# A change to a kernel

A Trainium2 kernel in raw Bass. Each change is traced through the code before it is run; then its result is given, and at the end why.

## The inputs

From the reference program:

~~~python
kernel_name = 'mk_pixart_resid_d1_seqx_r8_116e7c'
~~~

The reference program's inputs, by name, type and shape:

~~~text
x: float32 [8, 128, 256]
ctx_2048: float32 [8, 128, 256]
itok_B_779_1933: int32 [8]
L0_ffn_Wg: float32 [256, 8]
L0_ffn_W1: float32 [8, 256, 352]
L0_ffn_W3: float32 [8, 256, 352]
L0_ffn_W2: float32 [8, 352, 256]
L0_ffn_sw1: float32 [256, 352]
L0_ffn_sw3: float32 [256, 352]
L0_ffn_sw2: float32 [352, 256]
~~~

## The kernel

This version passes the check below. Parts that the changes do not touch are left out, as marked.

~~~python
from contextlib import ExitStack
import concourse.bass as bass
import numpy as np
from concourse import mybir
F32 = mybir.dt.float32
F32R = mybir.dt.float32r
BF16 = mybir.dt.bfloat16
I32 = mybir.dt.int32
U32 = mybir.dt.uint32
ALU = mybir.AluOpType
ACT = mybir.ActivationFunctionType
AX_X = mybir.AxisListType.X
P = 128
B, D = 8, 256
H, HD = 8, 16
NH = B * H
NG = NH // 4
E, C, F = 8, 128, 352
DC = D // P
FC = 3
FL = F - 2 * P
SCALE = 1.0 / (64 ** 0.5 * float(np.log(20)))
EPS = 1e-5
HEADS = (0, 2, 5, 7, 1, 3, 4, 6)
ROWS = 32
NS = 3
NPT = 3
LAG = 7
FIRST = 12
IDLE_TURNS = 50
UNREAD = {0: 6, 2: 4, 4: 4, 6: 3, 7: 2, 8: 2, 9: 2}
TURNS = NH // 2
CHUNKS = ((0, 1), (1, 2), (2, 4), (4, 6), (6, B))
EAGER = 2
LATE = {2: 1, 3: 7, 4: 14}
IDENT, TRI, ECOL, NUMBER = 0, P, 2 * P, 2 * P + B * E
OWN, SHIFT = NUMBER + B, NUMBER + B + 2
CONST_COLS = SHIFT + 2
WG = E
S1, S3, S2 = 0, DC * (F + WG), DC * (F + WG) + DC * F
SCOLS = S2 + FC * D
W1, W3, W2 = 0, DC * F, 2 * DC * F
WCOLS = W2 + FC * D
UP_HALVES = ((W1, W3), (W3, W2))
NW = 5
DW = D + 2
NO_TOKEN = 4 * B * P
LOADS = ((0, 1), (1, 2), (2, 4), (4, E))
END = TURNS + LAG
def turns(offset, *last):
    return [4 * b + offset for b in range(B - len(last))] + [END + n for n in last]
WEIGH = [(2 * m + LAG + 3, 2 * m + LAG + 4) for m in range(NG)]
OUT_COPY, OUT_TURN, OUT_SCALE = turns(LAG + 6, 3), turns(LAG + 7, 4), turns(LAG + 7, 5)
OUT_BACK, OUT_ADD, STATS = turns(LAG + 8, 6), turns(LAG + 8, 7), turns(LAG + 8, 7)
TRSTD, TNORM = turns(LAG + 9, 8), turns(LAG + 9, 9)
TTURN, THI, TLOW = turns(LAG + 10, 10), turns(LAG + 10, 11), turns(LAG + 10, 12)
TAIL = END + 3
SHARED_SPLIT = 14
SHARED_PIECES = [(n * SCOLS // 6, (n + 1) * SCOLS // 6) for n in range(6)]
VALUES = [b + 1 for b in range(B)]
MROW = [4 * b + 4 for b in range(B)]
X_USERS = sorted((t, kind, b) for kind, of in (("maxima", MROW), ("output", OUT_TURN), ("back", OUT_BACK),
                                               ("tokens", TTURN)) for b, t in enumerate(of))
ROUTE = ("lmax", "ldif", "cand", "first", "oh", "cum", "pos", "past", "slot", "idx", "rec", "lsum", "ltwo",
         "gate")
ROUTED = ((0, 3), (3, 6), (6, B))
def routed(part, step):
    return part * len(ROUTE) + ROUTE.index(step) + 1
def constants():
    c = np.zeros((P, CONST_COLS), np.float32)
    r = np.arange(P)
    c[r, IDENT + r] = 1.0
    c[:, TRI:TRI + P] = r[:, None] <= r[None, :]
    c[:, ECOL:NUMBER] = np.tile(E - np.arange(E), B)[None, :]
    c[:, NUMBER:OWN] = P * np.arange(B)[None, :] + r[:, None]
    for half in range(2):
        c[:, OWN + half] = r // HD % 2 == half
        c[:, SHIFT + half] = r % ROWS == HD * (1 - half)
    return c
def block_kernel(nc, x, ctx_in, lens, wg, w1, w3, w2, sw1, sw3, sw2, consts, out):
    with ExitStack() as es:
        def sb(name, shape, dt):
            return es.enter_context(nc.sbuf_tensor(name, shape, dt))
        def sem(name):
            return es.enter_context(nc.semaphore(name))
        xd_dram = nc.dram_tensor("expert_rows", [E * C, DW], F32, kind="Internal").ap()
        out_rows = out.rearrange("b p d -> (b p) d")
        cst = sb("cst", [P, CONST_COLS], F32)
        trib = sb("trib", [P, P], BF16)
        onesb = sb("onesb", [P, P], BF16)
        xs = sb("xs", [P, B, D], F32)
        cs = sb("cs", [P, B, D], F32)
        rk = sb("rk", [P, B, DW], F32)
        qz = sb("qz", [P, B, 2, D], F32)
        kz = sb("kz", [P, B, 2, D], F32)
        vext = sb("vext", [P, B, 2, H, 2 * HD], F32)
        st = sb("st", [P, B, 6], F32)
# ... lines 98 to 100 left out
        rs = sb("rs", [P, B, 2], F32)
        mrs = sb("mrs", [P, B, 2], F32)
        leni = sb("leni", [P, B], I32)
        lenf = sb("lenf", [P, B], F32)
        lnlen = sb("lnlen", [P, B], F32)
        lnown = sb("lnown", [P, B, 2], F32)
        epst = sb("epst", [P, 1], F32)
        nm = sb("nm", [P, 2, 2, H], F32)
        mrow = sb("mrow", [H, 2, D], F32)
        rinv = sb("rinv", [P, 2, 2 * H], F32)
        att = sb("att", [P, 2, 2, P], F32)
        st2 = sb("st2", [P, B, 6], F32)
        mv2 = sb("mv2", [P, B, 2], F32)
        lnv2 = sb("lnv2", [P, B], F32)
        rstd2 = sb("rstd2", [P, B], F32)
        mrs2 = sb("mrs2", [P, B], F32)
        x2 = rk
        xhi = sb("xhi", [P, B, DC, P], F32R)
        xlo = sb("xlo", [P, B, DC, P], F32R)
# ... lines 120 to 151 left out
        with ExitStack() as attention:
            pt = attention.enter_context(nc.sbuf_tensor("pt", [P, NPT, 4, 2 * D], F32))
            osum = attention.enter_context(nc.sbuf_tensor("osum", [P, 2, 2 * D], F32))
# ... lines 155 to 161 left out
        bank = [es.enter_context(nc.psum_tensor(f"bank{i}", [P, 512], F32)) for i in range(8)]
        mx_bank, sc_bank, O, X = bank[0:NS], bank[NS:2 * NS], bank[6], bank[7]
        turned_out, back = X[:].rearrange("p (u h e) -> p u h e", u=2, h=H), X[:, 0:D]
# ... lines 165 to 178 left out
        cst_copied, len_f, len_ln, len_own = sem("cst_copied"), sem("len_f"), sem("len_ln"), sem("len_own")
        k_eager, k_made, q_eager, q_made = (sem(s) for s in ("k_eager", "k_made", "q_eager", "q_made"))
        q_stats, q_mv, q_ln, q_rstd, q_rs, q_shift = (
            sem(s) for s in ("q_stats", "q_mv", "q_ln", "q_rstd", "q_rs", "q_shift"))
        v_turned, v_copied = sem("v_turned"), sem("v_copied")
        scored, maxed = sem("scored"), sem("maxed")
        nm_turned, nm_row = sem("nm_turned"), sem("nm_row")
        shifted, exped, valued = sem("shifted"), sem("exped"), sem("valued")
        o_copied, o_turned, inverted, scaled, o_back, added = (
            sem(s) for s in ("o_copied", "o_turned", "inverted", "scaled", "o_back", "added"))
        x_stats, x_mv, x_ln, x_rstd, x_shift, x2_made = (
            sem(s) for s in ("x_stats", "x_mv", "x_ln", "x_rstd", "x_shift", "x2_made"))
        x_turned, x_hi, x_lo = sem("x_turned"), sem("x_hi"), sem("x_lo")
        s_hi, s_lo = sem("s_hi"), sem("s_lo")
        up_done, silu_done, lg_copied, h_made = (sem(s) for s in ("up_done", "silu_done", "lg_copied", "h_made"))
        route, route_tanh, pos_done = sem("route"), sem("route_tanh"), sem("pos_done")
        h_turned, h_hi, h_lo, down_done, shared_added = (
            sem(s) for s in ("h_turned", "h_hi", "h_lo", "down_done", "shared_added"))
        ew_hi, ew_lo, ew_lo_pool = sem("ew_hi"), sem("ew_lo"), sem("ew_lo_pool")
        xe_turned, xe_hi, xe_lo, eh_turned, eh_copied, e_up, e_silu, e_h, e_down, e_out = (
            sem(s) for s in ("xe_turned", "xe_hi", "xe_lo", "eh_turned", "eh_copied", "e_up", "e_silu", "e_h",
                             "e_down", "e_out"))
        block = es.enter_context(nc.Block())
        def ring_pass(n, size):
            return n // size + 1
        chunk_of = [next(i for i, (a, z) in enumerate(CHUNKS) if a <= b < z) for b in range(B)]
        @block.sync
        def _(sp):
            def load_chunk(dst, src, i, done):
                a, z = CHUNKS[i]
                sp.dma_start(dst[:, a:z, :], src[a:z].rearrange("b p d -> p b d")).then_inc(done[i], 16)
            def load_maxima(b):
                sp.wait_ge(nm_row, b + 1)
                for half in range(2):
                    sp.dma_start(qz[HD * (1 - half):P:ROWS, b, half, :],
                                 mrow[4 * half:4 * half + 4, b % 2, :]).then_inc(ld_m[b % 2], 16)
            def load_expert(e):
                n = e % NW
                if e == 0:
                    sp.wait_ge(s_lo, len(SHARED_PIECES))
                if NW <= e < NW + 2:
                    sp.wait_ge(ew_lo_pool, 2 * (e - NW + 1))
                if e == NW + 2:
                    sp.wait_ge(ew_lo, 2)
                t = wts[n]
                sp.dma_start(t[:, W1:W3].rearrange("p (c f) -> p c f", c=DC),
                             w1[e].rearrange("(c p) f -> p c f", p=P)).then_inc(ld_w[n], 16)
                sp.dma_start(t[:, W3:W2].rearrange("p (c f) -> p c f", c=DC),
                             w3[e].rearrange("(c p) f -> p c f", p=P)).then_inc(ld_w[n], 16)
                if e >= NW:
                    sp.wait_ge(e_down, e - NW + 1)
                sp.dma_start(t[:, W2:W2 + 2 * D].rearrange("p (c d) -> p c d", c=2),
                             w2[e, 0:2 * P].rearrange("(c p) d -> p c d", p=P)).then_inc(ld_w[n], 16)
                sp.dma_start(t[0:FL, W2 + 2 * D:WCOLS], w2[e, 2 * P:F]).then_inc(ld_w[n], 16)
            load_chunk(xs, x, 0, ld_x)
            sp.dma_start(cst[:], consts).then_inc(ld_cst, 16)
            sp.dma_start(leni[:], bass.AP(tensor=lens.tensor, offset=lens.offset,
                                          ap=[[0, P], [1, B]])).then_inc(ld_len, 16)
            for i in range(1, len(CHUNKS)):
                load_chunk(xs, x, i, ld_x)
                if i >= EAGER:
                    load_chunk(cs, ctx_in, i, ld_ctx)
            s1 = sraw[:, S1:S3].rearrange("p (c f) -> p c f", c=DC)
            sp.dma_start(s1[:, :, 0:F], sw1.rearrange("(c p) f -> p c f", p=P)).then_inc(ld_shared, 16)
            sp.dma_start(s1[:, :, F:], wg.rearrange("(c p) f -> p c f", p=P)).then_inc(ld_shared, 16)
            sp.dma_start(sraw[:, S3:S2].rearrange("p (c f) -> p c f", c=DC),
                         sw3.rearrange("(c p) f -> p c f", p=P)).then_inc(ld_shared, 16)
            sp.dma_start(sraw[:, S2:S2 + 2 * D].rearrange("p (c d) -> p c d", c=2),
                         sw2[0:2 * P].rearrange("(c p) d -> p c d", p=P)).then_inc(ld_shared, 16)
            sp.wait_ge(pad_set, 1)
            sp.dma_start(sraw[0:FL, S2 + 2 * D:], sw2[2 * P:F]).then_inc(ld_shared, 16)
            for b in range(B):
                load_maxima(b)
                if b + 1 < NW:
                    load_expert(b + 1)
                if b + 1 == NW:
                    sp.wait_ge(empty_set, 2)
                    sp.dma_start(xd_dram.rearrange("(n p) d -> p n d", p=P),
                                 zero[:].unsqueeze(1).broadcast_to([P, E, DW])).then_inc(xd_zeroed, 16)
            load_expert(0)
            sp.wait_ge(xd_sent, 16 * B)
            xd = xd_dram.rearrange("(n p) d -> p n d", p=P)
            for i, (a, z) in enumerate(LOADS):
                sp.dma_start(xe[:, a:z, :], xd[:, a:z, :]).then_inc(ld_xe[i], 16)
            for b in range(B):
                sp.wait_ge(shared_added, b + 1)
                sp.dma_start(out[b], xs[:, b, :]).then_inc(base_stored, 16)
            for e in range(NW, E):
                load_expert(e)
        @block.gpsimd
        def _(pool):
            nc.gpsimd.memset(epst[:], EPS).then_inc(eps_set, 1)
            nc.gpsimd.memset(onesb[:], 1.0).then_inc(ones_set, 1)
            nc.gpsimd.memset(vext[:, :, :, :, HD:], 1.0).then_inc(ones_set, 1)
            def queries(b, half):
                pool.wait_ge(q_shift, chunk_of[b] + 1)
                nc.gpsimd.tensor_scalar(qz[:, b, half, :], xs[:, b, :], rs[:, b, half:half + 1],
                                        mrs[:, b, half:half + 1], ALU.mult, ALU.add).then_inc(q_made, 1)
            def keys(b):
                a, z = CHUNKS[chunk_of[b]]
                pool.wait_ge(ld_ctx[chunk_of[b]], 16)
                for half in range(2):
                    nc.gpsimd.tensor_scalar(kz[:, b, half, :], cs[:, b, :], cst[:, OWN + half:OWN + half + 1],
                                            cst[:, SHIFT + half:SHIFT + half + 1], ALU.mult,
                                            ALU.add).then_inc(k_made, 1)
            pool.wait_ge(ones_set, 2)
            nc.gpsimd.memset(zero[:], 0.0).then_inc(empty_set, 1)
            pool.wait_ge(empty_set, 1)
            nc.gpsimd.memset(zero[:, D:D + 1].bitcast(U32), NO_TOKEN).then_inc(empty_set, 1)
            pool.wait_ge(empty_set, 2)
            nc.gpsimd.memset(sraw[FL:P, S2 + 2 * D:], 0.0).then_inc(pad_set, 1)
            pool.wait_ge(pad_set, 1)
            pool.wait_ge(ld_cst, 16)
            for b in range(EAGER):
                queries(b, 1)
            def token_norm(b):
                pool.wait_ge(x_rstd, b + 1)
                nc.gpsimd.tensor_tensor(mrs2[:, b:b + 1], mv2[:, b, 0:1], rstd2[:, b:b + 1],
                                        ALU.mult).then_inc(x_shift, 1)
                pool.wait_ge(x_shift, b + 1)
                nc.gpsimd.tensor_scalar(x2[:, b, 0:D], xs[:, b, :], rstd2[:, b:b + 1], mrs2[:, b:b + 1],
                                        ALU.mult, ALU.subtract).then_inc(x2_made, 1)
            def split_shared(i):
                a, z = SHARED_PIECES[i]
                pool.wait_ge(ld_shared, 16 * 5)
                nc.gpsimd.tensor_copy(shi[:, a:z], sraw[:, a:z]).then_inc(s_hi, 1)
                pool.wait_ge(s_hi, i + 1)
                nc.gpsimd.tensor_tensor(slo[:, a:z], sraw[:, a:z], shi[:, a:z].bitcast(F32),
                                        ALU.subtract).then_inc(s_lo, 1)
            for t in range(TAIL):
                for i, begin in LATE.items():
                    if t == begin:
                        for b in range(*CHUNKS[i]):
                            keys(b)
                    if t == begin + 1:
                        for b in range(*CHUNKS[i]):
                            queries(b, 0)
                            queries(b, 1)
                if t in TNORM[:B - 2]:
                    token_norm(TNORM.index(t))
                i, rest = divmod(t - SHARED_SPLIT, 3)
                if rest == 0 and 0 <= i < len(SHARED_PIECES):
                    split_shared(i)
            def send_rows(part):
                a, z = ROUTED[part]
                pool.wait_ge(xd_zeroed, 16)
                pool.wait_ge(x2_made, z)
                pool.wait_ge(numbered, 1)
                pool.wait_ge(route, routed(part, "gate"))
                for b in range(a, z):
                    nc.gpsimd.indirect_dma_start(
                        xd_dram, bass.IndirectOffsetOnAxis(ap=idx_s[:, b:b + 1], axis=0), x2[:, b, :], None,
                        bounds_check=E * C - 1, oob_is_err=False).then_inc(xd_sent, 16)
            def expert_low(e, k):
                a, z = UP_HALVES[k]
                pool.wait_ge(ew_hi, 2 * e + k + 1)
                nc.gpsimd.tensor_tensor(elo[e][:, a:z], wts[e][:, a:z], ehi[e][:, a:z].bitcast(F32),
                                        ALU.subtract).then_inc(ew_lo_pool, 1)
# ... lines 337 to 343 left out
            def number(e):
                return bass.IndirectOffsetOnAxis(ap=xe[:, e, D:D + 1].bitcast(U32), axis=0)
            pool.wait_ge(base_stored, 16 * B)
            for i, (a, z) in enumerate(LOADS):
                pool.wait_ge(ld_xe[i], 16)
                for e in range(a, z):
                    nc.gpsimd.indirect_dma_start(
                        res[:, e, :], None, out_rows, number(e),
                        bounds_check=B * P - 1, oob_is_err=False).then_inc(gathered[e], 16)
            for e in range(E):
                pool.wait_ge(gathered[e], 16)
            for e in range(E):
                pool.wait_ge(e_out, e + 1)
                nc.gpsimd.indirect_dma_start(
                    out_rows, number(e), res[:, e, :], None,
                    bounds_check=B * P - 1, oob_is_err=False).then_inc(out_sent, 16)
            pool.wait_ge(out_sent, 16 * E)
        @block.vector
        def _(dve):
            def query_stats(i):
                a, z = CHUNKS[i]
                dve.wait_ge(ld_x[i], 16)
                for b in range(a, z):
                    nc.vector.bn_stats(st[:, b, :], xs[:, b, :]).then_inc(q_stats, 1)
                for b in range(a, z):
                    dve.wait_ge(q_stats, b + 1)
                    nc.vector.bn_aggr(mv[:, b, :], st[:, b, :]).then_inc(q_mv, 1)
            def query_scales(i):
                a, z = CHUNKS[i]
                wide = [P, z - a, 2]
                dve.wait_ge(q_rstd, i + 1)
                dve.wait_ge(len_own, 1)
                nc.vector.scalar_tensor_tensor(rs[:, a:z, :], rstd[:, a:z].unsqueeze(2).broadcast_to(wide), SCALE,
                                               lnown[:, a:z, :], ALU.mult, ALU.mult).then_inc(q_rs, 1)
                dve.wait_ge(q_rs, i + 1)
                nc.vector.scalar_tensor_tensor(mrs[:, a:z, :], mv[:, a:z, 0:1].broadcast_to(wide), -1.0,
                                               rs[:, a:z, :], ALU.mult, ALU.mult).then_inc(q_shift, 1)
            def eager_queries(b):
                dve.wait_ge(q_rs, chunk_of[b] + 1)
                nc.vector.tensor_scalar(qz[:, b, 0, :], xs[:, b, :], mv[:, b, 0:1], rs[:, b, 0:1],
                                        ALU.subtract, ALU.mult).then_inc(q_eager, 1)
            query_stats(0)
            dve.wait_ge(ld_len, 16)
# ... lines 387 to 389 left out
            nc.vector.tensor_tensor(lnown[:], lnlen[:].unsqueeze(2).broadcast_to([P, B, 2]),
                                    cst[:, OWN:OWN + 2].unsqueeze(1).broadcast_to([P, B, 2]),
                                    ALU.mult).then_inc(len_own, 1)
            for b in range(EAGER):
                query_scales(b)
# ... lines 395 to 399 left out
            def maximum(n):
                b, i = divmod(n, H)
                h = HEADS[i]
                dve.wait_ge(scored, n + 1)
                if i == 0 and b >= 2:
                    dve.wait_ge(nm_turned, b - 1)
                place = 4 * (h % 2) + h // 2
                scores_bank = bank[n % (2 * NS) if n < FIRST else n % NS]
                nc.vector.tensor_reduce(nm[:, b % 2, :, place], scores_bank[:].rearrange("p (u c) -> p u c", u=2),
                                        AX_X, ALU.max, negate=True).then_inc(maxed, 1)
            def scale_output(b):
                n = b % 2
                dve.wait_ge(o_turned, b + 1)
                nc.vector.reciprocal(rinv[:, n, :].rearrange("p (u h) -> p u h", u=2),
                                     turned_out[:, :, :, HD]).then_inc(inverted, 1)
                dve.wait_ge(inverted, b + 1)
                if b >= 2:
                    dve.wait_ge(o_back, b - 1)
                nc.vector.tensor_tensor(
                    att[:, n].rearrange("p u (h d) -> p u h d", h=H),
                    turned_out[:, :, :, 0:HD],
                    rinv[:, n, :].rearrange("p (u h) -> p u h", u=2).unsqueeze(3).broadcast_to([P, 2, H, HD]),
                    ALU.mult).then_inc(scaled, 1)
            def add_attention(b):
                dve.wait_ge(o_back, b + 1)
                nc.vector.tensor_tensor(xs[:, b, :], back, xs[:, b, :], ALU.add).then_inc(added, 1)
            def token_stats(b):
                dve.wait_ge(added, b + 1)
                nc.vector.bn_stats(st2[:, b, :], xs[:, b, :]).then_inc(x_stats, 1)
                dve.wait_ge(x_stats, b + 1)
                nc.vector.bn_aggr(mv2[:, b, :], st2[:, b, :]).then_inc(x_mv, 1)
            def token_norm(b):
                dve.wait_ge(x_rstd, b + 1)
                nc.vector.tensor_scalar(x2[:, b, 0:D], xs[:, b, :], mv2[:, b, 0:1], rstd2[:, b:b + 1],
                                        ALU.subtract, ALU.mult).then_inc(x2_made, 1)
            def low_tokens(b):
                dve.wait_ge(x_hi, b + 1)
                nc.vector.tensor_tensor(xlo[:, b].rearrange("p c t -> p (c t)"), X[:, 0:D],
                                        xhi[:, b].rearrange("p c t -> p (c t)").bitcast(F32),
                                        ALU.subtract).then_inc(x_lo, 1)
            def choose(part):
                a, z = ROUTED[part]
# ... lines 442 to 448 left out
                nc.vector.scalar_tensor_tensor(
                    cand[:, a:z, :].rearrange("p b e -> p (b e)"), ldif[:, a:z, :].rearrange("p b e -> p (b e)"), 0.0,
                    cst[:, ECOL + E * a:ECOL + E * z], ALU.is_ge, ALU.mult).then_inc(route, 1)
                dve.wait_ge(route, routed(part, "cand"))
                nc.vector.tensor_reduce(first[:, a:z], cand[:, a:z, :], AX_X, ALU.max).then_inc(route, 1)
# ... lines 454 to 456 left out
            def find_rows(part):
                a, z = ROUTED[part]
                dve.wait_ge(pos_done, part + 1)
                nc.vector.tensor_tensor(cum[:, a:z, :], counts[:, E * a:E * z].rearrange("p (b e) -> p b e", e=E),
                                        oh[:, a:z, :], ALU.mult).then_inc(route, 1)
                dve.wait_ge(route, routed(part, "cum"))
                nc.vector.tensor_reduce(pos[:, a:z], cum[:, a:z, :], AX_X, ALU.add).then_inc(route, 1)
                dve.wait_ge(route, routed(part, "pos"))
                nc.vector.tensor_scalar(past[:, a:z], pos[:, a:z], float(C), float(2 * E * C), ALU.is_gt,
                                        ALU.mult).then_inc(route, 1)
                nc.vector.scalar_tensor_tensor(slot[:, a:z], first[:, a:z], -float(C), pos[:, a:z], ALU.mult,
                                               ALU.add).then_inc(route, 1)
                dve.wait_ge(route, routed(part, "slot"))
                nc.vector.scalar_tensor_tensor(idx_s[:, a:z], slot[:, a:z], float(E * C - 1), past[:, a:z], ALU.add,
                                               ALU.add).then_inc(route, 1)
            def weigh_tokens(part):
                a, z = ROUTED[part]
                dve.wait_ge(route_tanh, 2 * part + 2)
                nc.vector.reciprocal(lrec[:, a:z, :], lden[:, a:z, :]).then_inc(route, 1)
                dve.wait_ge(route, routed(part, "rec"))
                nc.vector.tensor_reduce(lsum[:, a:z], lrec[:, a:z, :], AX_X, ALU.add).then_inc(route, 1)
                dve.wait_ge(route, routed(part, "lsum"))
                nc.vector.tensor_scalar(gate[:, a:z], lsum[:, a:z], 2.0, -float(E), ALU.mult, ALU.add).then_inc(route, 1)
                dve.wait_ge(route, routed(part, "ltwo"))
                nc.vector.reciprocal(x2[:, a:z, D + 1:DW], gate[:, a:z].unsqueeze(2)).then_inc(route, 1)
            def shared_hidden(b):
                dve.wait_ge(silu_done, b + 1)
                nc.vector.tensor_tensor(hs[:, b, 0:F], u3_bank[b % 3][:, 0:F], sig[:, b % 2, :],
                                        ALU.mult).then_inc(h_made, 1)
            for t in range(TAIL):
                if t < TURNS:
                    maximum(2 * t)
                    maximum(2 * t + 1)
                for i, begin in LATE.items():
                    if t == begin:
                        query_stats(i)
                    if t == begin + 1:
                        query_scales(i)
                for when, work in ((OUT_SCALE, scale_output), (OUT_ADD, add_attention), (STATS, token_stats),
                                     (TNORM[B - 2:], token_norm), (TLOW, low_tokens)):
                    if t in when:
                        work(when.index(t) + (B - 2 if work is token_norm else 0))
                if t == END + 1:
                    dve.wait_ge(shifted, NH)
                    nc.vector.memset(hs[:, :, F:], 0.0).then_inc(hpad_set, 1)
                    nc.vector.memset(he[:, :, F:], 0.0).then_inc(hpad_set, 1)
            def shared_low(b):
                dve.wait_ge(h_hi, b + 1)
                nc.vector.tensor_tensor(hTlo[:, b % 2], ht_bank[b % 2][:, 0:FC * P], hThi[:, b % 2].bitcast(F32),
                                        ALU.subtract).then_inc(h_lo, 1)
            def shared_add(b):
                dve.wait_ge(down_done, b + 1)
                nc.vector.tensor_tensor(xs[:, b, :], y_bank[b % 2][:, 0:D], xs[:, b, :],
                                        ALU.add).then_inc(shared_added, 1)
            def expert_low(e, k):
                a, z = UP_HALVES[k]
                dve.wait_ge(ew_hi, 2 * e + k + 1)
                nc.vector.tensor_tensor(elo[e % 4][:, a:z], wts[e % NW][:, a:z], ehi[e % 4][:, a:z].bitcast(F32),
                                        ALU.subtract).then_inc(ew_lo, 1)
            def rows_low(e):
                dve.wait_ge(xe_hi, e + 1)
                if e >= 2:
                    dve.wait_ge(e_up, e - 1)
                rows_bank = ht_bank[e] if e < 2 else y_bank[e % 2]
                nc.vector.tensor_tensor(rlo[:, e % 2], rows_bank[:, 0:D], rhi[:, e % 2].bitcast(F32),
                                        ALU.subtract).then_inc(xe_lo, 1)
            def expert_hidden(e):
                dve.wait_ge(e_silu, e + 1)
                if e >= 2:
                    dve.wait_ge(eh_turned, e - 1)
                nc.vector.tensor_tensor(he[:, e % 2, 0:F], u3_bank[e % 2][:, 0:F], sig[:, e % 2, :],
                                        ALU.mult).then_inc(e_h, 1)
            def expert_out(e):
                dve.wait_ge(gathered[e], 16)
                dve.wait_ge(e_down, e + 1)
                nc.vector.scalar_tensor_tensor(res[:, e, :], y_bank[(e + 1) % 2][:, 0:D], xe[:, e, D + 1:DW],
                                               res[:, e, :], ALU.mult, ALU.add).then_inc(e_out, 1)
            scale_output(B - 1)
            add_attention(B - 1)
# ... lines 536 to 575 left out
        def _(act):
# ... lines 577 to 580 left out
            def eager_keys(b):
                act.wait_ge(ld_ctx[b], 16)
                act.wait_ge(ld_cst, 16)
                for half in range(2):
                    nc.scalar.activation(kz[:, b, half, :], cs[:, b, :], ACT.Identity,
                                         scale=cst[:, OWN + half:OWN + half + 1],
                                         bias=cst[:, SHIFT + half:SHIFT + half + 1]).then_inc(k_eager, 1)
            def query_rstd(i):
                a, z = CHUNKS[i]
                act.wait_ge(q_mv, z)
                nc.scalar.activation(lnv[:, a:z], mv[:, a:z, 1], ACT.Ln, bias=epst[:, 0:1]).then_inc(q_ln, 1)
                act.wait_ge(q_ln, i + 1)
                nc.scalar.activation(rstd[:, a:z], lnv[:, a:z], ACT.Exp, scale=-0.5).then_inc(q_rstd, 1)
            def values(b):
                act.wait_ge(v_turned, b + 1)
                if b == 0:
                    act.wait_ge(ones_set, 2)
                nc.scalar.copy(vext[:, b, :, :, 0:HD],
                               O[:, 0:2 * P].rearrange("p (c h d) -> p c h d", c=2,
                                                                     h=H)).then_inc(v_copied, 1)
# ... lines 601 to 605 left out
            def maxima_rows(b):
                act.wait_ge(nm_turned, b + 1)
                if b >= 2:
                    act.wait_ge(ld_m[b % 2], 32 * (b // 2))
                nc.scalar.copy(mrow[:, b % 2, :], X[0:H, 0:D]).then_inc(nm_row, 1)
            def exponentials(n):
                g = n // 4
                act.wait_ge(shifted, n + 1)
                if g >= NPT:
                    act.wait_ge(valued, g - NPT + 1)
                nc.scalar.activation(pt[:, g % NPT, n % 4, :], sc_bank[n % NS][:], ACT.Exp).then_inc(exped, 1)
            def copy_output(b):
                act.wait_ge(valued, 2 * b + 2)
                if b >= 2:
                    act.wait_ge(o_turned, b - 1)
                nc.scalar.copy(osum[:, b % 2, :], O[:]).then_inc(o_copied, 1)
            def token_rstd(b):
                act.wait_ge(x_mv, b + 1)
                nc.scalar.activation(lnv2[:, b:b + 1], mv2[:, b, 1:2], ACT.Ln, bias=epst[:, 0:1]).then_inc(x_ln, 1)
                act.wait_ge(x_ln, b + 1)
                nc.scalar.activation(rstd2[:, b:b + 1], lnv2[:, b:b + 1], ACT.Exp, scale=-0.5).then_inc(x_rstd, 1)
            def high_tokens(b):
                act.wait_ge(x_turned, b + 1)
                nc.scalar.copy(xhi[:, b].rearrange("p c t -> p (c t)"), X[:, 0:D]).then_inc(x_hi, 1)
            def half_tanh(part):
                a, z = ROUTED[part]
                act.wait_ge(route, routed(part, "ldif"))
                nc.scalar.activation(ltan[:, a:z, :], ldif[:, a:z, :], ACT.Tanh, scale=0.5).then_inc(route_tanh, 1)
                act.wait_ge(route_tanh, 2 * part + 1)
                nc.scalar.activation(lden[:, a:z, :], ltan[:, a:z, :], ACT.Copy, scale=-1.0, bias=1.0).then_inc(route_tanh, 1)
            def shared_silu(b):
                act.wait_ge(up_done, b + 1)
                if b >= 2:
                    act.wait_ge(h_made, b - 1)
                nc.scalar.activation(sig[:, b % 2, :], u1_bank[b % 3][:, 0:F], ACT.Silu).then_inc(silu_done, 1)
            def shared_logits(b):
                act.wait_ge(up_done, b + 1)
                nc.scalar.copy(lg[:, b, :], u1_bank[b % 3][:, F:F + E]).then_inc(lg_copied, 1)
# ... lines 644 to 659 left out
            def expert_high(e, k):
                a, z = UP_HALVES[k]
                act.wait_ge(ld_w[e % NW], 16 * 4 * ring_pass(e, NW))
                if e < 2:
                    act.wait_ge(valued, NG)
                elif e == 2:
                    act.wait_ge(up_done, B)
                elif e == 3:
                    act.wait_ge(down_done, B)
                else:
                    act.wait_ge(e_up, e - 3)
                nc.scalar.copy(ehi[e % 4][:, a:z], wts[e % NW][:, a:z]).then_inc(ew_hi, 1)
            def shared_high(b):
                act.wait_ge(h_turned, b + 1)
                if b >= 2:
                    act.wait_ge(down_done, b - 1)
                nc.scalar.copy(hThi[:, b % 2], ht_bank[b % 2][:, 0:FC * P]).then_inc(h_hi, 1)
            def expert_rows(e):
                act.wait_ge(xe_turned, e + 1)
                if e >= 2:
                    act.wait_ge(e_up, e - 1)
                rows_bank = ht_bank[e] if e < 2 else y_bank[e % 2]
                nc.scalar.copy(rhi[:, e % 2], rows_bank[:, 0:D]).then_inc(xe_hi, 1)
            def expert_hT(e):
                act.wait_ge(eh_turned, e + 1)
                if e >= 2:
                    act.wait_ge(e_down, e - 1)
                nc.scalar.copy(hTe[:, e % 2, :], ht_bank[e % 2][:, 0:FC * P]).then_inc(eh_copied, 1)
            def expert_silu(e):
                act.wait_ge(e_up, e + 1)
                if e >= 2:
                    act.wait_ge(e_h, e - 1)
                nc.scalar.activation(sig[:, e % 2, :], u1_bank[e % 2][:, 0:F], ACT.Silu).then_inc(e_silu, 1)
# ... lines 693 to 736 left out
        def _(pe):
            ident = cst[:, IDENT:IDENT + P]
            def idle_turn(r):
                nc.tensor.matmul(bank[r][:, 0:P], onesb[ROWS * r:ROWS * r + ROWS, :], onesb[ROWS * r:ROWS * r + ROWS, :],
                                 start=True, stop=True)
            pe.wait_ge(ones_set, 1)
            for _ in range(IDLE_TURNS):
                for r in range(4):
                    idle_turn(r)
            pe.wait_ge(ld_cst, 16)
            def x_free(kind, b):
                n = next(i for i, u in enumerate(X_USERS) if u[1:] == (kind, b))
                if n:
                    _, last, k = X_USERS[n - 1]
                    pe.wait_ge({"maxima": nm_row, "output": scaled, "back": added, "tokens": x_lo}[last], k + 1)
            def unread(t):
                if t in (5, 6, 7):
                    pe.wait_ge(nm_row, 1)
                if t == 9:
                    pe.wait_ge(nm_row, 2)
                for _ in range(UNREAD.get(t, 0)):
                    nc.tensor.matmul(X[:].rearrange("p (n c) -> p n c", c=P), onesb[:],
                                     onesb[:].unsqueeze(1).broadcast_to([P, 4, P]), start=True, stop=True)
            def turn_values(b):
                pe.wait_ge(ld_ctx[chunk_of[b]], 16)
                if b >= 1:
                    pe.wait_ge(v_copied, b)
                for c in range(2):
                    mm = nc.tensor.transpose(O[:, c * P:(c + 1) * P], cs[:, b, c * P:(c + 1) * P], ident)
                mm.then_inc(v_turned, 1)
            def place(n):
                b, i = divmod(n, H)
                first = ROWS * (HEADS[i] // 2)
                return b, HEADS[i] % 2, slice(first, first + ROWS)
            def scores(n, u):
# ... lines 772 to 781 left out
                if n >= 2 * NS and u == 0:
                    pe.wait_ge(maxed, n - 2 * NS + 1 if n < FIRST + NS else n - NS + 1)
                mm = nc.tensor.matmul(scores_bank[:, u * D:(u + 1) * D], qz[rows, b, half, u * P:(u + 1) * P],
                                      kz[rows, b, half, :], start=True, stop=True)
                if u == 1:
                    mm.then_inc(scored, 1)
            def turn_maxima(b):
                pe.wait_ge(maxed, H * (b + 1))
                x_free("maxima", b)
                for u in range(2):
                    mm = nc.tensor.transpose(X[0:H, u * P:(u + 1) * P], nm[:, b % 2, u, :], ident)
                mm.then_inc(nm_turned, 1)
            def shifted_scores(n, c):
                b, half, rows = place(n)
                if n < NS and c == 0:
                    pe.wait_ge(maxed, FIRST - NS + n + 1)
                if n % H == 0 and c == 0:
                    pe.wait_ge(ld_m[b % 2], 32 * ring_pass(b, 2))
                if n >= NS and c == 0:
                    pe.wait_ge(exped, n - NS + 1)
                mm = nc.tensor.matmul(sc_bank[n % NS][:, c * D:(c + 1) * D], kz[rows, b, half, c * P:(c + 1) * P],
                                      qz[rows, b, half, :], start=True, stop=True)
                if c == 1:
                    mm.then_inc(shifted, 1)
            def weigh_values(m, c):
# ... lines 807 to 810 left out
                if first == 0 and b >= 1:
                    pe.wait_ge(o_copied, b)
                for i in range(4):
                    h = HEADS[4 * first + i]
# ... lines 815 to 818 left out
                if c == 1:
                    mm.then_inc(valued, 1)
            def turn_output(b):
                pe.wait_ge(o_copied, b + 1)
                x_free("output", b)
                for u in range(2):
                    for g in range(2):
                        mm = nc.tensor.transpose(X[:, (2 * u + g) * P:(2 * u + g + 1) * P],
                                                 osum[:, b % 2, g * D + u * P:g * D + (u + 1) * P], ident)
                mm.then_inc(o_turned, 1)
            def turn_back(b):
                x_free("back", b)
                for u in range(2):
                    mm = nc.tensor.transpose(back[:, u * P:(u + 1) * P], att[:, b % 2, u, :], ident)
                mm.then_inc(o_back, 1)
            def turn_tokens(b):
                pe.wait_ge(x2_made, b + 1)
                x_free("tokens", b)
                for c in range(DC):
                    mm = nc.tensor.transpose(X[:, c * P:(c + 1) * P], x2[:, b, c * P:(c + 1) * P], ident)
                mm.then_inc(x_turned, 1)
            def weights(t, base, width, c, n):
                return t[:, base + c * width:base + c * width + n]
            def shared_up(b, c):
                if c == 0:
                    pe.wait_ge(x_lo, b + 1)
                    if b == 0:
                        pe.wait_ge(maxed, NH)
                        pe.wait_ge(s_lo, len(SHARED_PIECES))
                    if b == 1:
                        pe.wait_ge(exped, NH)
                    if b == 2:
                        pe.wait_ge(o_copied, B)
                    if b >= 3:
                        pe.wait_ge(h_made, b - 2)
                        pe.wait_ge(lg_copied, b - 2)
                u1, u3 = u1_bank[b % 3][:, 0:F + WG], u3_bank[b % 3][:, 0:F]
                for xpart, parts in ((xhi, (shi, slo)), (xlo, (shi,))):
                    for part in parts:
                        a, z = (c == 0 and xpart is xhi and part is shi), (c == DC - 1 and xpart is xlo)
                        nc.tensor.matmul(u1, xpart[:, b, c, :], weights(part, S1, F + WG, c, F + WG), start=a, stop=z,
                                         skip_group_check=True)
                        mm = nc.tensor.matmul(u3, xpart[:, b, c, :], weights(part, S3, F, c, F), start=a, stop=z,
                                              skip_group_check=True)
                if c == DC - 1:
                    mm.then_inc(up_done, 1)
            def count_tokens(part):
                a, z = ROUTED[part]
                pe.wait_ge(route, routed(part, "oh"))
                if part == 0:
                    pe.wait_ge(ones_set, 2)
                    pe.wait_ge(cst_copied, 1)
                    pe.wait_ge(x_lo, B)
                else:
                    pe.wait_ge(route, routed(part - 1, "cum"))
# ... lines 874 to 881 left out
            for t in range(TAIL):
# ... lines 883 to 893 left out
                for part in range(2):
                    for k in range(2):
                        if LAG <= t < TURNS:
                            scores(2 * t + k, part)
                        if 0 <= t - LAG < TURNS:
                            shifted_scores(2 * (t - LAG) + k, part)
                if t in UNREAD:
                    unread(t)
                for b in range(B):
                    if t == VALUES[b]:
                        turn_values(b)
                for when, work in ((MROW, turn_maxima), (OUT_TURN, turn_output), (OUT_BACK, turn_back),
                                     (TTURN, turn_tokens)):
                    if t in when:
                        work(when.index(t))
                if t == END:
                    shared_up(0, 0)
            def turn_hidden(b):
                pe.wait_ge(h_made, b + 1)
                if b == 0:
                    pe.wait_ge(hpad_set, 1)
                if b == 1:
                    pe.wait_ge(h_made, 6)
                    pe.wait_ge(lg_copied, 6)
                if b >= 2:
                    pe.wait_ge(h_lo, b - 1)
                for c in range(FC):
                    mm = nc.tensor.transpose(ht_bank[b % 2][:, c * P:(c + 1) * P], hs[:, b, c * P:(c + 1) * P], ident)
                mm.then_inc(h_turned, 1)
            def shared_down(b):
# ... lines 924 to 927 left out
                if b == 1:
                    pe.wait_ge(route, routed(len(ROUTED) - 1, "cum"))
                if b >= 2:
                    pe.wait_ge(shared_added, b - 1)
# ... lines 932 to 938 left out
            def turn_rows(e):
                pe.wait_ge(ld_xe[next(i for i, (a, z) in enumerate(LOADS) if a <= e < z)], 16)
                if e < 2:
                    pe.wait_ge(h_lo, B - 1 + e)
                elif e < 4:
                    pe.wait_ge(shared_added, B - 3 + e)
                if e >= 5:
                    pe.wait_ge(e_out, e - 4)
                rows_bank = ht_bank[e] if e < 2 else y_bank[e % 2]
                for c in range(DC):
                    mm = nc.tensor.transpose(rows_bank[:, c * P:(c + 1) * P], xe[:, e, c * P:(c + 1) * P], ident)
                mm.then_inc(xe_turned, 1)
# ... lines 951 to 971 left out
            def turn_expert_hidden(e):
                pe.wait_ge(e_h, e + 1)
                if e == 0:
                    pe.wait_ge(hpad_set, 2)
                if e >= 2:
                    pe.wait_ge(eh_copied, e - 1)
                for c in range(FC):
                    mm = nc.tensor.transpose(ht_bank[e % 2][:, c * P:(c + 1) * P], he[:, e % 2, c * P:(c + 1) * P],
                                             ident)
                mm.then_inc(eh_turned, 1)
            def expert_down(e):
                pe.wait_ge(eh_copied, e + 1)
                if e + 3 < E:
                    pe.wait_ge(xe_lo, e + 4)
                else:
                    pe.wait_ge(e_out, e - 1)
                for c in range(FC):
                    rows = P if c < 2 else FL
                    mm = nc.tensor.matmul(y_bank[(e + 1) % 2][:, 0:D], hTe[0:rows, e % 2, c * P:(c + 1) * P],
                                          wts[e % NW][0:rows, W2 + c * D:W2 + (c + 1) * D],
                                          start=(c == 0), stop=(c == FC - 1))
                mm.then_inc(e_down, 1)
# ... lines 994 to 1033 left out
def kernel(x, ctx_2048, itok_B_779_1933, L0_ffn_Wg, L0_ffn_W1, L0_ffn_W3, L0_ffn_W2, L0_ffn_sw1, L0_ffn_sw3,
# ... lines 1035 to 1043 left out
    for name, a in given.items():
        a = np.ascontiguousarray(a)
        arrays[f"in_{name}"] = a
        args.append(nc.dram_tensor(f"in_{name}", a.shape, mybir.dt.from_np(a.dtype), kind="ExternalInput").ap())
    out = nc.dram_tensor("out", (B, P, D), F32, kind="ExternalOutput").ap()
# ... lines 1049 to 1052 left out
~~~

## The check

Each version is built for the chip and then run in the instruction-level simulator with its race detector on. The run must end, and the outputs must be finite and agree with the reference within bounds. A version can fail by a data race, a semaphore race, a deadlock, NaN or inf, wrong values, a read of memory that it has not written, or a refusal by the build. The simulator fills memory that was never written with NaN and refuses most reads of bytes that still belong to an earlier tile.

## Change 1, to the kernel above

~~~diff
--- before.py
+++ after.py
@@ -47,20 +47,24 @@
 NO_TOKEN = 4 * B * P
 LOADS = ((0, 1), (1, 2), (2, 4), (4, E))
 END = TURNS + LAG
-def turns(offset, *last):
-    return [4 * b + offset for b in range(B - len(last))] + [END + n for n in last]
 WEIGH = [(2 * m + LAG + 3, 2 * m + LAG + 4) for m in range(NG)]
-OUT_COPY, OUT_TURN, OUT_SCALE = turns(LAG + 6, 3), turns(LAG + 7, 4), turns(LAG + 7, 5)
-OUT_BACK, OUT_ADD, STATS = turns(LAG + 8, 6), turns(LAG + 8, 7), turns(LAG + 8, 7)
-TRSTD, TNORM = turns(LAG + 9, 8), turns(LAG + 9, 9)
-TTURN, THI, TLOW = turns(LAG + 10, 10), turns(LAG + 10, 11), turns(LAG + 10, 12)
+OUT_COPY = [4 * b + LAG + 6 for b in range(B - 1)]
+MOVED = B - 2
+OUT_INVERT = [4 * b + LAG + 10 for b in range(MOVED - 1)] + [END - 3]
+STATS = [t + 1 for t in OUT_INVERT] + [END]
+TRSTD = [t + 2 for t in OUT_INVERT] + [END + 1]
+TNORM = [t + 2 for t in OUT_INVERT] + [END + 2]
+TTURN = [t + 4 for t in OUT_INVERT] + [END + 2]
+THI, TLOW = TTURN, [t + 5 for t in OUT_INVERT[:-1]] + [END + 1, END + 2]
+OUT_TURN, OUT_BACK = END - 1, END
 TAIL = END + 3
 SHARED_SPLIT = 14
 SHARED_PIECES = [(n * SCOLS // 6, (n + 1) * SCOLS // 6) for n in range(6)]
 VALUES = [b + 1 for b in range(B)]
 MROW = [4 * b + 4 for b in range(B)]
-X_USERS = sorted((t, kind, b) for kind, of in (("maxima", MROW), ("output", OUT_TURN), ("back", OUT_BACK),
-                                               ("tokens", TTURN)) for b, t in enumerate(of))
+X_USERS = sorted([(t, "maxima", b) for b, t in enumerate(MROW)] + [(t, "tokens", b) for b, t in enumerate(TTURN)]
+                 + [(OUT_TURN, "output", MOVED), (OUT_BACK, "back", MOVED), (END + 4, "output", B - 1),
+                    (END + 5, "back", B - 1), (END + 6, "tokens", B - 1)])
 ROUTE = ("lmax", "ldif", "cand", "first", "oh", "cum", "pos", "past", "slot", "idx", "rec", "lsum", "ltwo",
          "gate")
 ROUTED = ((0, 3), (3, 6), (6, B))
@@ -85,6 +89,7 @@
             return es.enter_context(nc.semaphore(name))
         xd_dram = nc.dram_tensor("expert_rows", [E * C, DW], F32, kind="Internal").ap()
         out_rows = out.rearrange("b p d -> (b p) d")
+        sums_dram = nc.dram_tensor("sums", [MOVED, P, 2 * D], F32, kind="Internal").ap()
         cst = sb("cst", [P, CONST_COLS], F32)
         trib = sb("trib", [P, P], BF16)
         onesb = sb("onesb", [P, P], BF16)
@@ -107,6 +112,7 @@
         epst = sb("epst", [P, 1], F32)
         nm = sb("nm", [P, 2, 2, H], F32)
         mrow = sb("mrow", [H, 2, D], F32)
+        onat = sb("onat", [P, 2, 2, D], F32)
         rinv = sb("rinv", [P, 2, 2 * H], F32)
         att = sb("att", [P, 2, 2, P], F32)
         st2 = sb("st2", [P, B, 6], F32)
@@ -186,6 +192,10 @@
         shifted, exped, valued = sem("shifted"), sem("exped"), sem("valued")
         o_copied, o_turned, inverted, scaled, o_back, added = (
             sem(s) for s in ("o_copied", "o_turned", "inverted", "scaled", "o_back", "added"))
+        o_sent = [sem(f"o_sent{i}") for i in range(2)]
+        o_moved = [sem(f"o_moved{i}") for i in range(2)]
+        sums_inverted, values_scaled, values_added = (
+            sem(s) for s in ("sums_inverted", "values_scaled", "values_added"))
         x_stats, x_mv, x_ln, x_rstd, x_shift, x2_made = (
             sem(s) for s in ("x_stats", "x_mv", "x_ln", "x_rstd", "x_shift", "x2_made"))
         x_turned, x_hi, x_lo = sem("x_turned"), sem("x_hi"), sem("x_lo")
@@ -212,6 +222,17 @@
                 for half in range(2):
                     sp.dma_start(qz[HD * (1 - half):P:ROWS, b, half, :],
                                  mrow[4 * half:4 * half + 4, b % 2, :]).then_inc(ld_m[b % 2], 16)
+            def move_output(b):
+                n = b % 2
+                sp.wait_ge(o_copied, b + 1)
+                sp.dma_start(sums_dram[b], osum[:, n, :]).then_inc(o_sent[n], 16)
+                sp.wait_ge(o_sent[n], 16 * ring_pass(b, 2))
+                if b >= 2:
+                    sp.wait_ge(values_added, b - 1)
+                parts = sums_dram[b].rearrange("(j s d) (g c) -> s g j d c", j=4, s=2, g=2)
+                for half in range(2):
+                    for g in range(2):
+                        sp.dma_start(onat[64 * g:64 * g + 64, n, half, :], parts[half, g]).then_inc(o_moved[n], 16)
             def load_expert(e):
                 n = e % NW
                 if e == 0:
@@ -249,6 +270,8 @@
             sp.dma_start(sraw[0:FL, S2 + 2 * D:], sw2[2 * P:F]).then_inc(ld_shared, 16)
             for b in range(B):
                 load_maxima(b)
+                if b >= 2:
+                    move_output(b - 2)
                 if b + 1 < NW:
                     load_expert(b + 1)
                 if b + 1 == NW:
@@ -298,6 +321,13 @@
                 pool.wait_ge(x_shift, b + 1)
                 nc.gpsimd.tensor_scalar(x2[:, b, 0:D], xs[:, b, :], rstd2[:, b:b + 1], mrs2[:, b:b + 1],
                                         ALU.mult, ALU.subtract).then_inc(x2_made, 1)
+            def scale_and_add(b):
+                pool.wait_ge(sums_inverted, b + 1)
+                nc.gpsimd.tensor_tensor(onat[:, b % 2, 0, :], onat[:, b % 2, 0, :], onat[:, b % 2, 1, :],
+                                        ALU.mult).then_inc(values_scaled, 1)
+                pool.wait_ge(values_scaled, b + 1)
+                nc.gpsimd.tensor_tensor(xs[:, b, :], onat[:, b % 2, 0, :], xs[:, b, :],
+                                        ALU.add).then_inc(values_added, 1)
             def split_shared(i):
                 a, z = SHARED_PIECES[i]
                 pool.wait_ge(ld_shared, 16 * 5)
@@ -314,7 +344,9 @@
                         for b in range(*CHUNKS[i]):
                             queries(b, 0)
                             queries(b, 1)
-                if t in TNORM[:B - 2]:
+                if t in OUT_INVERT:
+                    scale_and_add(OUT_INVERT.index(t))
+                if t in TNORM[:MOVED]:
                     token_norm(TNORM.index(t))
                 i, rest = divmod(t - SHARED_SPLIT, 3)
                 if rest == 0 and 0 <= i < len(SHARED_PIECES):
@@ -408,23 +440,27 @@
                 nc.vector.tensor_reduce(nm[:, b % 2, :, place], scores_bank[:].rearrange("p (u c) -> p u c", u=2),
                                         AX_X, ALU.max, negate=True).then_inc(maxed, 1)
             def scale_output(b):
-                n = b % 2
-                dve.wait_ge(o_turned, b + 1)
+                n, done = b % 2, b - MOVED + 1
+                dve.wait_ge(o_turned, done)
                 nc.vector.reciprocal(rinv[:, n, :].rearrange("p (u h) -> p u h", u=2),
                                      turned_out[:, :, :, HD]).then_inc(inverted, 1)
-                dve.wait_ge(inverted, b + 1)
-                if b >= 2:
-                    dve.wait_ge(o_back, b - 1)
+                dve.wait_ge(inverted, done)
                 nc.vector.tensor_tensor(
                     att[:, n].rearrange("p u (h d) -> p u h d", h=H),
                     turned_out[:, :, :, 0:HD],
                     rinv[:, n, :].rearrange("p (u h) -> p u h", u=2).unsqueeze(3).broadcast_to([P, 2, H, HD]),
                     ALU.mult).then_inc(scaled, 1)
+            def invert_sums(b):
+                dve.wait_ge(o_moved[b % 2], 64 * ring_pass(b, 2))
+                nc.vector.reciprocal(onat[:, b % 2, 1, :], onat[:, b % 2, 1, :]).then_inc(sums_inverted, 1)
             def add_attention(b):
-                dve.wait_ge(o_back, b + 1)
+                dve.wait_ge(o_back, b - MOVED + 1)
                 nc.vector.tensor_tensor(xs[:, b, :], back, xs[:, b, :], ALU.add).then_inc(added, 1)
             def token_stats(b):
-                dve.wait_ge(added, b + 1)
+                if b < MOVED:
+                    dve.wait_ge(values_added, b + 1)
+                else:
+                    dve.wait_ge(added, b - MOVED + 1)
                 nc.vector.bn_stats(st2[:, b, :], xs[:, b, :]).then_inc(x_stats, 1)
                 dve.wait_ge(x_stats, b + 1)
                 nc.vector.bn_aggr(mv2[:, b, :], st2[:, b, :]).then_inc(x_mv, 1)
@@ -492,10 +528,17 @@
                         query_stats(i)
                     if t == begin + 1:
                         query_scales(i)
-                for when, work in ((OUT_SCALE, scale_output), (OUT_ADD, add_attention), (STATS, token_stats),
-                                     (TNORM[B - 2:], token_norm), (TLOW, low_tokens)):
+                if t == OUT_TURN:
+                    scale_output(MOVED)
+                if t == OUT_BACK:
+                    add_attention(MOVED)
+                for when, work in ((OUT_INVERT, invert_sums), (STATS, token_stats)):
                     if t in when:
-                        work(when.index(t) + (B - 2 if work is token_norm else 0))
+                        work(when.index(t))
+                if t == TNORM[MOVED]:
+                    token_norm(MOVED)
+                if t in TLOW:
+                    low_tokens(TLOW.index(t))
                 if t == END + 1:
                     dve.wait_ge(shifted, NH)
                     nc.vector.memset(hs[:, :, F:], 0.0).then_inc(hpad_set, 1)
@@ -617,7 +660,7 @@
             def copy_output(b):
                 act.wait_ge(valued, 2 * b + 2)
                 if b >= 2:
-                    act.wait_ge(o_turned, b - 1)
+                    act.wait_ge(o_sent[b % 2], 16 * (b // 2))
                 nc.scalar.copy(osum[:, b % 2, :], O[:]).then_inc(o_copied, 1)
             def token_rstd(b):
                 act.wait_ge(x_mv, b + 1)
@@ -748,7 +791,8 @@
                 n = next(i for i, u in enumerate(X_USERS) if u[1:] == (kind, b))
                 if n:
                     _, last, k = X_USERS[n - 1]
-                    pe.wait_ge({"maxima": nm_row, "output": scaled, "back": added, "tokens": x_lo}[last], k + 1)
+                    pe.wait_ge({"maxima": nm_row, "output": scaled, "back": added, "tokens": x_lo}[last],
+                               k - MOVED + 1 if last in ("output", "back") else k + 1)
             def unread(t):
                 if t in (5, 6, 7):
                     pe.wait_ge(nm_row, 1)
@@ -902,10 +946,13 @@
                 for b in range(B):
                     if t == VALUES[b]:
                         turn_values(b)
-                for when, work in ((MROW, turn_maxima), (OUT_TURN, turn_output), (OUT_BACK, turn_back),
-                                     (TTURN, turn_tokens)):
+                for when, work in ((MROW, turn_maxima), (TTURN, turn_tokens)):
                     if t in when:
                         work(when.index(t))
+                if t == OUT_TURN:
+                    turn_output(MOVED)
+                if t == OUT_BACK:
+                    turn_back(MOVED)
                 if t == END:
                     shared_up(0, 0)
             def turn_hidden(b):
~~~

### Trace

1. The diff hunk by hunk.
 - Schedule constants: `turns` goes. `MOVED`, `OUT_INVERT` and scalar `OUT_TURN`/`OUT_BACK` arrive. `STATS`, `TRSTD`, `TNORM`, `TTURN`, `THI`, `TLOW` and `X_USERS` (the order of users of PSUM bank X) are rebuilt.
 - Buffers: DRAM `sums_dram` [6, 128, 512] and SBUF `onat` [P, 2, 2, D], 4 KiB a partition.
 - Semaphores: `o_sent[2]`, `o_moved[2]`, `sums_inverted`, `values_scaled`, `values_added`.
 - SP: `move_output(b)`, called as `move_output(b - 2)` after `load_maxima(b)`.
 - Pool: `scale_and_add`, writing `onat` and `xs`.
 - DVE: `invert_sums`; renumbered waits in `scale_output`, `add_attention` and `token_stats`; a new order inside the turn loop.
 - ACT: `copy_output` waits `o_sent` in place of `o_turned`.
 - PE: `x_free` renumbered; `turn_output` and `turn_back` run in the loop for batch 6 only.

2. The numbers. `TURNS` = 64 // 2 = 32, `LAG` = 7, `END` = 39, `MOVED` = 6, `TAIL` = 42.
 - `OUT_COPY` = 13, 17, 21, 25, 29, 33, 37.
 - `OUT_INVERT` = 17, 21, 25, 29, 33, 36.
 - `STATS` = 18, 22, 26, 30, 34, 37, 39. `TRSTD` = 19, 23, 27, 31, 35, 38, 40. `TNORM` = 19, 23, 27, 31, 35, 38, 41.
 - `TTURN` = `THI` = 21, 25, 29, 33, 37, 40, 41.
 - `TLOW` = 22, 26, 30, 34, 38, 40, 41.
 - `OUT_TURN` = 38, `OUT_BACK` = 39.

3. Does the DRAM round trip put each row where `xs` needs it? The old path turned `osum` row 32j + e of column group g into head h = 4g + j, with values at e < 16 and sums from e = 16; `turn_back` then placed (h, d) on partition 16h + d. The new view `"(j s d) (g c) -> s g j d c"` with j = 4, s = 2 has d = 16 and sends row 32j + 16s + d, group g, to `onat[64 * g + 16 * j + d, n, s, :]`. This is the same partition, and the column c is the query position. The sum is repeated over all 16 rows because `vext[:, :, :, :, HD:]` is set to 1.0 throughout. The values agree. The destination [64, 256] and source [4, 16, 256] hold equal element counts; the Trainium skill does not say whether a builder wants equal shapes.

4. Are the DMA semaphores sound? For b = 0, `o_sent[0]` reaches 16 and SP waits 16 before it reads `sums_dram[0]` back, which is the wait the Trainium skill's DMA page requires between a DMA write and a dependent DMA read. Four reads bring `o_moved[0]` to 64, and `invert_sums(0)` waits 64. For b = 4, SP waits `values_added` >= 3, so batch 2 is consumed before `onat[:, 0]` is overwritten and before `o_moved[0]` rises past 128. ACT at b = 6 waits `o_sent[0]` >= 48 (batches 0, 2, 4), and at b = 7 `o_sent[1]` >= 48 (1, 3, 5). The counts fit.

5. Can Pool and DVE meet over `x2_made`? Pool supplies 0..5 and DVE supplies 6 and 7. DVE's `token_norm(6)` in turn 41 follows `low_tokens(5)` in turn 40, which needs `x_hi` >= 6, hence `x_turned` >= 6, hence `x2_made` >= 6 from Pool. The increments are ordered.

6. Does SP stall the middle turns? `move_output(2)` runs after `load_maxima(4)` (turn 20), and needs `o_copied` >= 3 (turn 21) and `values_added` >= 1 (turn 17). `invert_sums(2)` is in turn 25. The next row of maxima, batch 5, is turned in turn 24 and first needed by `shifted_scores` in turn 27. Nothing circular appears there.

7. `X_USERS` sorted gives: maxima 0..4 (4, 8, 12, 16, 20), tokens 0 (21), maxima 5 (24), tokens 1 (25), maxima 6 (28), tokens 2 (29), maxima 7 (32), tokens 3 (33), tokens 4 (37), output 6 (38), back 6 (39), tokens 5 (40), tokens 6 (41), then output, back and tokens 7. For each entry, is the release given by its reader ahead of anything blocking that reader?
 - maxima 5 in turn 24 needs `x_lo` >= 1; `low_tokens(0)` is in DVE turn 22. It arrives.
 - maxima 7 in turn 32 needs `x_lo` >= 3; `low_tokens(2)` is in turn 30.
 - tokens 4 in turn 37 needs `x_lo` >= 4; `low_tokens(3)` is in turn 34.
 - output 6 in turn 38 follows tokens 4, so `pe.wait_ge(x_lo, 5)` stands in `turn_output(6)` before its transposes. The fifth `x_lo` comes from `low_tokens(4)`, and `TLOW[4]` = 33 + 5 = 38, the same turn.

8. Where does `low_tokens(4)` stand in DVE's turn 38? The printed loop body runs `if t == OUT_TURN: scale_output(MOVED)` first, then `add_attention`, the `OUT_INVERT`/`STATS` pair, `token_norm`, and last `if t in TLOW: low_tokens(TLOW.index(t))`. `scale_output(6)` has `done` = 6 - 6 + 1 = 1 and begins with `dve.wait_ge(o_turned, 1)`.

9. Who raises `o_turned`? Only `mm.then_inc(o_turned, 1)` in `turn_output`, now called in the loop solely as `turn_output(MOVED)` in turn 38; the call for batch 7 comes later on PE. So `o_turned` is 0 when DVE waits for 1. PE must pass `x_lo` >= 5 to issue those transposes, and `x_lo` is 4, from `low_tokens(0..3)`. The fifth increment sits behind DVE's wait in one in-order stream. PE waits on DVE and DVE waits on PE.

10. Can anything else break the circle? `x_lo` is incremented only in DVE's `low_tokens`. A DVE wait holds all later instructions of that engine, and the Trainium skill gives VectorE a strict FIFO queue, so `low_tokens(4)` cannot overtake. In the earlier code `OUT_TURN` fell one turn after `TLOW` (18 after 17), so the release came first; the new turn 38 removes that gap.

11. Remaining places. `back` 6 waits `scaled` >= 1 and tokens 5 waits `added` >= 1; both numbers match the renumbering. `scale_output(7)` would wait `o_turned` >= 2, also consistent. `xs[:, b, :]` written by Pool is read by DVE behind `values_added`. These points do not change step 9. `weigh_values` is partly left out and no conclusion needs its missing lines.

12. Weighing. The turn-38 cycle is met on every schedule: PE at `x_lo` >= 5, DVE at `o_turned` >= 1. The only earlier possibility is a builder objection to the unequal DMA shapes in step 3, for which no printed line gives evidence. The memory and semaphore orderings that precede turn 38 close. The forecast is a deadlock.

Verdict before the run: it deadlocks (chance of passing: 3 in 100).

### Result

The version deadlocked.

~~~text
DeadlockException: Deadlock detected!
simulate(): machine quiescent with 29 timeline(s) still parked — deadlock:
  core 0 I-1255: parked on SemWait { wait: SyncWait { sync_type: semaphore, id: 179, ant_name: Some("x_mv"), wait_mode: sem_ge_imm, wait_value: Some(7), wait_reg: None }, receive_overhead_ns: 8 }
  core 0 I-162: parked on SemWait { wait: SyncWait { sync_type: semaphore, id: 121, ant_name: Some("xd_sent"), wait_mode: sem_ge_imm, wait_value: Some(128), wait_reg: None }, receive_overhead_ns: 0 }
  core 0 I-2337: parked on SemWait { wait: SyncWait { sync_type: semaphore, id: 186, ant_name: Some("x_lo"), wait_mode: sem_ge_imm, wait_value: Some(5), wait_reg: None }, receive_overhead_ns: 29 }
[cut]
~~~

## Trying a fix

Steps 8 and 9 found this. The printed `x_lo` >= 5 wait is PE's in `turn_output(6)`; the `x_mv` >= 7 line is ACT's `token_rstd(6)`, downstream. The message is cut before any `o_turned` line. DVE must run `low_tokens(4)` before `scale_output(MOVED)` in turn 38.

~~~diff
--- before.py
+++ after.py
@@ -529,6 +529,4 @@
                     if t == begin + 1:
                         query_scales(i)
-                if t == OUT_TURN:
-                    scale_output(MOVED)
                 if t == OUT_BACK:
                     add_attention(MOVED)
@@ -540,4 +538,6 @@
                 if t in TLOW:
                     low_tokens(TLOW.index(t))
+                if t == OUT_TURN:
+                    scale_output(MOVED)
                 if t == END + 1:
                     dve.wait_ge(shifted, NH)
~~~

In turn 38 `low_tokens(4)` now raises `x_lo` to 5, PE issues `turn_output(6)`, and DVE then meets `o_turned` >= 1. Turn 39 still finds `scaled` at 1. In turn 41 `token_norm(6)` still precedes `low_tokens(6)`, which moving the whole `TLOW` branch to the front would have broken. No count or space changes. The risk is a stale wait in left-out lines, or a race or value error after turn 38 that the deadlock hid. Chance of passing: 83 in 100.

The patched version passed the check.

The run confirms that moving `scale_output(MOVED)` behind the `TLOW` branch ends the deadlock and that no second fault lay behind it in the simulator; the patched version was not run on a chip. The patch cures the fault and gives up nothing: `scale_output(6)` needs `low_tokens(4)` in any case, and the DRAM path stays. Setting `TLOW[4]` to 37 is another place to mend, untried.

## Why change 1 failed

An engine's wait holds back every later instruction of its stream, so a release must not stand behind a wait that needs that release. The cycle follows from the printed wait order and from VectorE's strict FIFO queue (step 10). A chip would hang likewise (not run): both waits are unsatisfiable. In the passing kernel output 6 already stood in turn 38, but the user before it was tokens 5, released by `low_tokens(5)` in turn 37. The change left output 6 in turn 38 and put the release before it, now `low_tokens(4)`, in that same turn; the words "the new turn 38" in step 10 hold for `TLOW[4]`, not for the output.

The trace in hindsight. The forecast was right, by the true cause. Steps 7 to 9 decided it, and they hold. The result settles the doubt of step 3 about the unequal DMA shapes: the build accepted them, because the simulation ran. The pass of the patched version bears out the DVE side, since only the order of DVE's calls changed. It also agrees with the orderings of steps 4 and 5 for this run. The call for batch 7 in step 9 lies in left-out lines, but `done` = 1 needs only the first increment.

To carry over. When a schedule change moves the release of a shared buffer or the consumer of its next user, and one engine does both, read their order in that engine's stream: the release has to precede any wait on work that needs that release.
